# Recurrence phase: the residual, normalised input and beta sum moves from GpSimd to TensorE accumulation in the spare half of the PSUM banks that hold the turned-back states

A Trainium2 kernel in raw Bass, reviewed for correctness before it was run.

## The reference

~~~python
import numpy as np
import jax
import jax.numpy as jnp
def _softmax(x, axis=-1):
    return jax.nn.softmax(x, axis=axis)
def _gelu(x):
    return jax.nn.gelu(x, approximate=True)
def _silu(x):
    return jax.nn.silu(x)
def _sigmoid(x):
    return jax.nn.sigmoid(x)
def _layernorm(x, axis=-1, eps=1e-05):
    m = jnp.mean(x, axis=axis, keepdims=True)
    v = jnp.var(x, axis=axis, keepdims=True)
    return (x - m) / jnp.sqrt(v + eps)
def _scatter_add(tgt, idx, src, axis=0):
    return tgt.at[idx].add(src)
def _segment_sum(src, seg, n):
    return jax.ops.segment_sum(src, seg, n)
kernel_name = 'mk_hybrid_d1_jaxref_r8_083d00'
def setup_inputs(seed: int=0):
    np.random.seed(seed)
    _w = jnp.asarray
    def _L0_attn_a_setup():
        import jax, jax.numpy as jnp
        import numpy as np
        B, S, E, H, ML = (4, 128, 128, 16, 256)
        HD = E // H
        def _layernorm(x, g, b, eps=1e-05):
            m = x.mean(-1, keepdims=True)
            v = ((x - m) ** 2).mean(-1, keepdims=True)
            return (x - m) * jax.lax.rsqrt(v + eps) * g + b
        def _causal_mask(size, rel_pos):
            flipped = jnp.flip(rel_pos[:, :size], -1)
            neg_inf = jnp.full((rel_pos.shape[0], size), -jnp.inf, rel_pos.dtype)
            padded = jnp.concatenate([flipped, neg_inf], axis=-1)
            idx = jnp.arange(size)[None, :] - jnp.arange(size)[:, None] + size - 1
            return padded[:, idx]
        key = jax.random.key(seed)
        ks = jax.random.split(key, 8)
        s = 0.02
        return {'x': jax.random.normal(ks[0], (B, S, E), dtype=jnp.float32), 'rel_pos': jax.random.normal(ks[1], (H, ML), dtype=jnp.float32), 'in_proj_w': jax.random.normal(ks[2], (3 * E, E), dtype=jnp.float32) * s, 'in_proj_b': jnp.zeros((3 * E,), jnp.float32), 'out_w': jax.random.normal(ks[3], (E, E), dtype=jnp.float32) * s, 'out_b': jnp.zeros((E,), jnp.float32), 'w1': jax.random.normal(ks[4], (4 * E, E), dtype=jnp.float32) * s, 'b1': jnp.zeros((4 * E,), jnp.float32), 'w2': jax.random.normal(ks[5], (E, 4 * E), dtype=jnp.float32) * s, 'b2': jnp.zeros((E,), jnp.float32), 'ln1_g': jnp.ones((E,), jnp.float32), 'ln1_b': jnp.zeros((E,), jnp.float32), 'ln2_g': jnp.ones((E,), jnp.float32), 'ln2_b': jnp.zeros((E,), jnp.float32)}
    _L0_attn_a_in = _L0_attn_a_setup()
    def _L0_attn_b_setup():
        import jax, jax.numpy as jnp
        import numpy as np
        B, T, D, H = (8, 512, 128, 128)
        LN_EPS = 1e-05
        def _log_g(a):
            return jnp.where(a >= 0, jnp.log(jax.nn.relu(a) + 0.5), -jax.nn.softplus(-a))
        def _reference_tuple_inner(x, Wz, bz, Wh, bh, gamma, beta):
            k = jnp.einsum('btd,dh->bth', x, Wz) + bz
            log_coeffs = -jax.nn.softplus(k)
            log_z = -jax.nn.softplus(-k)
            log_tilde_h = _log_g(jnp.einsum('btd,dh->bth', x, Wh) + bh)
            log_values = log_z + log_tilde_h
            a_star = jnp.cumsum(log_coeffs, axis=1)
            log_h = a_star + jax.lax.cumlogsumexp(log_values - a_star, axis=1)
            h = jnp.exp(log_h)
            mean = jnp.mean(h, axis=-1, keepdims=True)
            var = jnp.mean(jnp.square(h - mean), axis=-1, keepdims=True)
            out = (h - mean) * jax.lax.rsqrt(var + LN_EPS) * gamma + beta
            out = out + x
            hidden = h[:, -1]
            return (out, hidden)
        key = jax.random.key(seed)
        ks = jax.random.split(key, 3)
        x = jax.random.normal(ks[0], (B, T, D), dtype=jnp.float32)
        Wz = jax.random.normal(ks[1], (D, H), dtype=jnp.float32) / np.sqrt(D)
        Wh = jax.random.normal(ks[2], (D, H), dtype=jnp.float32) / np.sqrt(D)
        bz = jnp.zeros((H,), dtype=jnp.float32)
        bh = jnp.zeros((H,), dtype=jnp.float32)
        gamma = jnp.ones((H,), dtype=jnp.float32)
        beta = jnp.zeros((H,), dtype=jnp.float32)
        return {'x': x, 'Wz': Wz, 'bz': bz, 'Wh': Wh, 'bh': bh, 'gamma': gamma, 'beta': beta}
    _L0_attn_b_in = _L0_attn_b_setup()
    def _L0_ffn_setup():
        import jax, jax.numpy as jnp
        import numpy as np
        D_MODEL, D_FF, N_EXPERTS, TOP_K = (128, 256, 8, 2)
        B, S = (2, 256)
        key = jax.random.key(seed)
        ks = jax.random.split(key, 6)
        sd = 1.0 / np.sqrt(D_MODEL)
        sf = 1.0 / np.sqrt(D_FF)
        return {'x': jax.random.normal(ks[0], (B, S, D_MODEL), jnp.float32), 'router_w': jax.random.normal(ks[1], (N_EXPERTS, D_MODEL), jnp.float32) * sd, 'gate_w': jax.random.normal(ks[2], (N_EXPERTS, D_MODEL, D_FF), jnp.float32) * sd, 'gate_b': jnp.zeros((N_EXPERTS, D_FF), jnp.float32), 'up_w': jax.random.normal(ks[3], (N_EXPERTS, D_MODEL, D_FF), jnp.float32) * sd, 'up_b': jnp.zeros((N_EXPERTS, D_FF), jnp.float32), 'down_w': jax.random.normal(ks[4], (N_EXPERTS, D_FF, D_MODEL), jnp.float32) * sf, 'down_b': jnp.zeros((N_EXPERTS, D_MODEL), jnp.float32)}
    _L0_ffn_in = _L0_ffn_setup()
    _d = {'L0_attn_a_x': _L0_attn_a_in['x'], 'L0_attn_a_rel_pos': _L0_attn_a_in['rel_pos'], 'L0_attn_a_in_proj_w': _L0_attn_a_in['in_proj_w'], 'L0_attn_a_in_proj_b': _L0_attn_a_in['in_proj_b'], 'L0_attn_a_out_w': _L0_attn_a_in['out_w'], 'L0_attn_a_out_b': _L0_attn_a_in['out_b'], 'L0_attn_a_w1': _L0_attn_a_in['w1'], 'L0_attn_a_b1': _L0_attn_a_in['b1'], 'L0_attn_a_w2': _L0_attn_a_in['w2'], 'L0_attn_a_b2': _L0_attn_a_in['b2'], 'L0_attn_a_ln1_g': _L0_attn_a_in['ln1_g'], 'L0_attn_a_ln1_b': _L0_attn_a_in['ln1_b'], 'L0_attn_a_ln2_g': _L0_attn_a_in['ln2_g'], 'L0_attn_a_ln2_b': _L0_attn_a_in['ln2_b'], 'L0_attn_b_Wz': _L0_attn_b_in['Wz'], 'L0_attn_b_bz': _L0_attn_b_in['bz'], 'L0_attn_b_Wh': _L0_attn_b_in['Wh'], 'L0_attn_b_bh': _L0_attn_b_in['bh'], 'L0_attn_b_gamma': _L0_attn_b_in['gamma'], 'L0_attn_b_beta': _L0_attn_b_in['beta'], 'L0_ffn_router_w': _L0_ffn_in['router_w'], 'L0_ffn_gate_w': _L0_ffn_in['gate_w'], 'L0_ffn_gate_b': _L0_ffn_in['gate_b'], 'L0_ffn_up_w': _L0_ffn_in['up_w'], 'L0_ffn_up_b': _L0_ffn_in['up_b'], 'L0_ffn_down_w': _L0_ffn_in['down_w'], 'L0_ffn_down_b': _L0_ffn_in['down_b']}
    _x0 = _d['L0_attn_a_x']
    _d['L0_attn_a_x'] = jax.random.normal(jax.random.fold_in(jax.random.key(seed), 1), (32, 256, 128), dtype=_x0.dtype)
    del _x0
    return _d
def reference(L0_attn_a_x, L0_attn_a_rel_pos, L0_attn_a_in_proj_w, L0_attn_a_in_proj_b, L0_attn_a_out_w, L0_attn_a_out_b, L0_attn_a_w1, L0_attn_a_b1, L0_attn_a_w2, L0_attn_a_b2, L0_attn_a_ln1_g, L0_attn_a_ln1_b, L0_attn_a_ln2_g, L0_attn_a_ln2_b, L0_attn_b_Wz, L0_attn_b_bz, L0_attn_b_Wh, L0_attn_b_bh, L0_attn_b_gamma, L0_attn_b_beta, L0_ffn_router_w, L0_ffn_gate_w, L0_ffn_gate_b, L0_ffn_up_w, L0_ffn_up_b, L0_ffn_down_w, L0_ffn_down_b):
    def _L0_attn_a_ref(x, rel_pos, in_proj_w, in_proj_b, out_w, out_b, w1, b1, w2, b2, ln1_g, ln1_b, ln2_g, ln2_b):
        import jax, jax.numpy as jnp
        import numpy as np
        B, S, E, H, ML = (4, 128, 128, 16, 256)
        HD = E // H
        def _layernorm(x, g, b, eps=1e-05):
            m = x.mean(-1, keepdims=True)
            v = ((x - m) ** 2).mean(-1, keepdims=True)
            return (x - m) * jax.lax.rsqrt(v + eps) * g + b
        def _causal_mask(size, rel_pos):
            flipped = jnp.flip(rel_pos[:, :size], -1)
            neg_inf = jnp.full((rel_pos.shape[0], size), -jnp.inf, rel_pos.dtype)
            padded = jnp.concatenate([flipped, neg_inf], axis=-1)
            idx = jnp.arange(size)[None, :] - jnp.arange(size)[:, None] + size - 1
            return padded[:, idx]
        b, s, e = x.shape
        xn = _layernorm(x, ln1_g, ln1_b)
        qkv = xn @ in_proj_w.T + in_proj_b
        q, k, v = jnp.split(qkv, 3, axis=-1)
        q = q.reshape(b, s, H, HD).transpose(0, 2, 1, 3)
        k = k.reshape(b, s, H, HD).transpose(0, 2, 1, 3)
        v = v.reshape(b, s, H, HD).transpose(0, 2, 1, 3)
        mask = _causal_mask(s, rel_pos)
        scores = jnp.einsum('bhqd,bhkd->bhqk', q, k) / np.sqrt(HD) + mask[None]
        attn = jax.nn.softmax(scores, axis=-1)
        o = jnp.einsum('bhqk,bhkd->bhqd', attn, v)
        o = o.transpose(0, 2, 1, 3).reshape(b, s, e)
        att_out = o @ out_w.T + out_b
        x = x + att_out
        xm = _layernorm(x, ln2_g, ln2_b)
        mlp = jax.nn.relu(xm @ w1.T + b1) @ w2.T + b2
        return x + mlp
    def _L0_attn_b_ref(x, Wz, bz, Wh, bh, gamma, beta):
        import jax, jax.numpy as jnp
        import numpy as np
        B, T, D, H = (8, 512, 128, 128)
        LN_EPS = 1e-05
        def _log_g(a):
            return jnp.where(a >= 0, jnp.log(jax.nn.relu(a) + 0.5), -jax.nn.softplus(-a))
        def _reference_tuple_inner(x, Wz, bz, Wh, bh, gamma, beta):
            k = jnp.einsum('btd,dh->bth', x, Wz) + bz
            log_coeffs = -jax.nn.softplus(k)
            log_z = -jax.nn.softplus(-k)
            log_tilde_h = _log_g(jnp.einsum('btd,dh->bth', x, Wh) + bh)
            log_values = log_z + log_tilde_h
            a_star = jnp.cumsum(log_coeffs, axis=1)
            log_h = a_star + jax.lax.cumlogsumexp(log_values - a_star, axis=1)
            h = jnp.exp(log_h)
            mean = jnp.mean(h, axis=-1, keepdims=True)
            var = jnp.mean(jnp.square(h - mean), axis=-1, keepdims=True)
            out = (h - mean) * jax.lax.rsqrt(var + LN_EPS) * gamma + beta
            out = out + x
            hidden = h[:, -1]
            return (out, hidden)
        return _reference_tuple_inner(x, Wz, bz, Wh, bh, gamma, beta)[0]
    def _L0_ffn_ref(x, router_w, gate_w, gate_b, up_w, up_b, down_w, down_b):
        import jax, jax.numpy as jnp
        import numpy as np
        D_MODEL, D_FF, N_EXPERTS, TOP_K = (128, 256, 8, 2)
        B, S = (2, 256)
        b, s, d = x.shape
        xf = x.reshape(b * s, d)
        n = xf.shape[0]
        router_logits = xf @ router_w.T
        probs = jax.nn.softmax(router_logits, axis=-1)
        topv, topi = jax.lax.top_k(probs, TOP_K)
        mask = jnp.zeros_like(probs).at[jnp.arange(n)[:, None], topi].set(1.0)
        probs = probs * mask
        probs = probs / (probs.sum(axis=-1, keepdims=True) + 1e-09)
        g = jnp.einsum('nd,edf->nef', xf, gate_w) + gate_b
        u = jnp.einsum('nd,edf->nef', xf, up_w) + up_b
        h = jax.nn.silu(g) * u
        expert_out = jnp.einsum('nef,efd->ned', h, down_w) + down_b
        y = jnp.einsum('ne,ned->nd', probs, expert_out)
        return y.reshape(b, s, d)
    x = L0_attn_a_x
    x = x + _L0_attn_a_ref(_layernorm(x, axis=-1), L0_attn_a_rel_pos, L0_attn_a_in_proj_w, L0_attn_a_in_proj_b, L0_attn_a_out_w, L0_attn_a_out_b, L0_attn_a_w1, L0_attn_a_b1, L0_attn_a_w2, L0_attn_a_b2, L0_attn_a_ln1_g, L0_attn_a_ln1_b, L0_attn_a_ln2_g, L0_attn_a_ln2_b)
    x = x + _L0_ffn_ref(_layernorm(x, axis=-1), L0_ffn_router_w, L0_ffn_gate_w, L0_ffn_gate_b, L0_ffn_up_w, L0_ffn_up_b, L0_ffn_down_w, L0_ffn_down_b)
    x = x + _L0_attn_b_ref(_layernorm(x, axis=-1), L0_attn_b_Wz, L0_attn_b_bz, L0_attn_b_Wh, L0_attn_b_bh, L0_attn_b_gamma, L0_attn_b_beta)
    x = x + _L0_ffn_ref(_layernorm(x, axis=-1), L0_ffn_router_w, L0_ffn_gate_w, L0_ffn_gate_b, L0_ffn_up_w, L0_ffn_up_b, L0_ffn_down_w, L0_ffn_down_b)
    return x
_drawn_inputs = setup_inputs
def setup_inputs(seed=0):
    import zlib
    import numpy as np
    out = dict(_drawn_inputs(seed))
    spreads = {'L0_attn_a_in_proj_b': (0.0, 0.351),
     'L0_attn_a_out_b': (0.0, 0.1),
     'L0_attn_a_b1': (0.0, 0.1),
     'L0_attn_a_b2': (0.0, 0.1),
     'L0_attn_a_ln1_g': (1.0, 0.6),
     'L0_attn_a_ln1_b': (0.0, 0.67),
     'L0_attn_a_ln2_g': (1.0, 0.6),
     'L0_attn_a_ln2_b': (0.0, 0.574),
     'L0_attn_b_bz': (0.0, 0.438),
     'L0_attn_b_bh': (0.0, 0.1),
     'L0_attn_b_gamma': (1.0, 0.2),
     'L0_attn_b_beta': (0.0, 0.1),
     'L0_ffn_gate_b': (0.0, 0.1),
     'L0_ffn_up_b': (0.0, 0.1),
     'L0_ffn_down_b': (0.0, 0.1)}
    factors = {'L0_attn_a_rel_pos': 4.726, 'L0_attn_a_in_proj_w': 3.751}
    for name, (base, spread) in spreads.items():
        noise = np.random.default_rng([zlib.crc32(name.encode()), seed]).standard_normal(out[name].shape)
        drawn = base * np.exp(spread * noise) if base else spread * noise
        out[name] = jnp.asarray(drawn.astype(out[name].dtype))
    for name, factor in factors.items():
        out[name] = (out[name] * factor).astype(out[name].dtype)
    return out
~~~

## The kernel before

This version passed the check below.

Parts that the change does not touch are left out, as marked.

~~~python
import concourse.bass as bass
from concourse import mybir
from contextlib import ExitStack, contextmanager
F32 = mybir.dt.float32
F32R = mybir.dt.float32r
BF16 = mybir.dt.bfloat16
F16 = mybir.dt.float16
I32 = mybir.dt.int32
ALU = mybir.AluOpType
ACT = mybir.ActivationFunctionType
AXX = mybir.AxisListType.X
P = 128
EPS = 1e-5
MASKED = -1.0e30
class Chain:
    def __init__(self, engine, semaphore):
        self.engine, self.semaphore, self.base, self.n = engine, semaphore, 0, 0
    def start(self, base):
        self.base, self.n = base, 0
    def mark(self, instruction):
        self.n += 1
        instruction.then_inc(self.semaphore, 1)
# ... lines 23 to 35 left out
def phase(nc):
    made = []
    def sem(name):
        made.append(nc.alloc_semaphore(name=name))
# ... lines 40 to 59 left out
def build(nc, ins, out):
    s = Shapes(ins["L0_attn_a_x"], ins["L0_attn_a_rel_pos"], ins["L0_attn_a_w1"], ins["L0_ffn_gate_w"])
    assert s.E == P and s.QT == 2 and s.H == 16 and s.HD == 8 and s.NE == 8
    with ExitStack() as kept:
        xres = kept.enter_context(nc.sbuf_tensor("xres", [P, s.TILES, s.E], F32))
        ident = kept.enter_context(nc.sbuf_tensor("ident", [P, P], F32))
        identb = kept.enter_context(nc.sbuf_tensor("identb", [P, P], BF16))
        w = {name: kept.enter_context(nc.sbuf_tensor(name, shape, dt)) for name, shape, dt in (
# ... lines 68 to 71 left out
        shares = [kept.enter_context(nc.sbuf_tensor(f"share{i}", [P, 2, s.TILES], F32)) for i in range(2)]
        slots_dram = nc.dram_tensor("expert_rows", (s.NE * s.CAP + s.NE * P, s.ROW), F32, kind="Internal").ap()
        choice_dram = nc.dram_tensor("choice_rows", (2 * s.N + 2 * s.NE * P, s.E), F32, kind="Internal").ap()
        with ExitStack() as mem:
            attention(nc, mem, s, ins, xres, ident, identb, w, shares[0], slots_dram)
        with ExitStack() as mem:
            expert_weights(nc, mem, s, ins, w, slots_dram)
            run_dispatched(nc, s, "first_", ident, w, slots_dram, choice_dram)
            recurrence(nc, s, ins, xres, ident, w, shares, slots_dram, choice_dram)
            run_dispatched(nc, s, "second_", ident, w, slots_dram, choice_dram)
        combine(nc, s, xres, shares[1], choice_dram, out)
class Dispatch:
    def __init__(self, nc, ctx, s, tag, w, share, depth):
        self.nc, self.s, self.w, self.share, self.last = nc, s, w, share, 0
        def sb(name, shape, dt=F32):
            return ctx.enter_context(nc.sbuf_tensor(tag + name, shape, dt))
        NE = s.NE
# ... lines 89 to 168 left out
    def labels(self, ring):
        E = self.s.E
# ... lines 171 to 178 left out
def slot_tables(nc, ctx, s, tag, w):
    def sb(name, shape, dt=F32):
        return ctx.enter_context(nc.sbuf_tensor(tag + name, shape, dt))
    NE, ST, V = s.NE, s.SLOT_TILES, nc.vector
# ... lines 183 to 215 left out
def attention(nc, ctx, s, ins, xres, ident, identb, w, share, slots_dram):
    H, HD, FF, B = s.H, s.HD, s.FF, s.B
    LANE = 32
    PAIRS = H // 2
    SLOTS = LANE // HD
    VW = 32
    RING = 3
    QUADS = H // 4
    BK = 3 * P
    ON_PE = ()
    ON_DVE = tuple(j for j in range(PAIRS) if j not in ON_PE)
    def sb(name, shape, dt=F32):
        return ctx.enter_context(nc.sbuf_tensor(name, shape, dt))
    def sem(name):
        return ctx.enter_context(nc.semaphore(name))
# ... lines 231 to 236 left out
    DEPTH = 8
# ... lines 238 to 256 left out
    with ExitStack() as c2:
        def sb2(name, shape, dt=F32):
            return c2.enter_context(nc.sbuf_tensor(name, shape, dt))
        def sem2(name):
            return c2.enter_context(nc.semaphore(name))
# ... lines 262 to 274 left out
        pw = [c2.enter_context(nc.psum_tensor(f"pw{i}", [P, 512], F32)) for i in range(4)]
        scratch = nc.dram_tensor("rel_padded", (H, 3 * P), F32, kind="Internal").ap()
# ... lines 277 to 284 left out
        NLOADS = 17
# ... lines 286 to 294 left out
        with nc.Block() as block:
# ... lines 296 to 340 left out
            def _(pool):
                ch = Chain(pool, gchain)
                nc.gpsimd.memset(relpad[:], MASKED).then_inc(padded, 1)
                ch.step(nc.gpsimd.memset(ident[:], 0.0))
                ch.step(nc.gpsimd.affine_select(out=ident[:], in_=ident[:], compare_op=ALU.not_equal, fill=1.0,
                                                base=0, pattern=[[-1, P]], channel_multiplier=1))
                ch.step(nc.gpsimd.memset(anti[:], 0.0))
# ... lines 348 to 371 left out
            def _(dve):
                ch = Chain(dve, vchain)
                dve.wait_ge(filled, 1)
                ch.step(nc.vector.tensor_copy(identb[:], ident[:]))
                ch.step(nc.vector.tensor_copy(identr[:], ident[:]))
                dve.wait_ge(loaded, 16 * (NLOADS + 1))
                ch.step(nc.vector.memset(ones[:], 1.0))
# ... lines 379 to 421 left out
            def _(pe):
                pe.wait_ge(loaded, 16 * (NLOADS + 1))
                pe.wait_ge(filled, 2)
                for c in range(4):
                    last = nc.tensor.transpose(pw[0][:, c * P:(c + 1) * P], wrow[:, c, :], ident[:])
                last.then_inc(full, 1)
                for c in range(4):
                    nc.tensor.transpose(pw[1][:, c * P:(c + 1) * P], wrow[:, 4 + c, :], ident[:])
                for c in range(4):
                    last = nc.tensor.transpose(pw[2][:, c * P:(c + 1) * P], w2row[:, c * P:(c + 1) * P], ident[:])
                last.then_inc(full, 1)
                pe.wait_ge(taken, 2)
                nc.tensor.transpose(pw[3][:, s.E:s.E + s.NE], rrow[:], ident[0:s.NE, 0:s.NE])
                for c in range(3):
                    nc.tensor.matmul(pw[0][:, FF // P + c:FF // P + c + 1], wqkv[:, c * s.E:(c + 1) * s.E], gcol[:, 1:2],
# ... lines 437 to 481 left out
    score_banks = ctx.enter_context(nc.psum_tensor("score_banks", [P, 2, 512], F32))
    max_banks = ctx.enter_context(nc.psum_tensor("max_banks", [P, 2, 512], F32))
    bankTW = ctx.enter_context(nc.psum_tensor("bankTW", [P, 2, 512], F32))
    bankO = ctx.enter_context(nc.psum_tensor("bankO", [P, 2, 512], F32))
# ... lines 486 to 505 left out
    FIRST, FULL = -3, 10
    T_USES = {"xmT": 2, "up": 2, "ot": 1, "row": 4, "oT": 1, "max": -1, "project": -3}
    W_USES = {"project": -2, "up": 2, "ot": 1, "router": 4, "norm": -3, "rank": 7, "att": 1, "down": 2}
# ... lines 509 to 519 left out
    BODIES = range(FIRST, B + FULL)
    OFF_PE = tuple(j for j in range(PAIRS) if j not in ON_PE)
# ... lines 522 to 532 left out
    UPPER, LOWER = ((0, 1), (0, 2)), (2, 1)
    COPIES = 2 * 3 + 1
    def rows(h):
        return slice(LANE * (h % 4), LANE * (h % 4 + 1))
    def heads(t):
        return t.rearrange("p t (h d) -> p (t h) d", d=HD)
    def tiles(b):
        return xres[:, bass.ds(2 * b, 2), :]
    def tile(b, t):
        return xres[:, bass.ds(2 * b + t, 1), :].rearrange("p a e -> p (a e)")
    with nc.Block() as block:
        @block.tensor
        def _(pe):
# ... lines 546 to 553 left out
            def norm_T(c):
# ... lines 555 to 558 left out
                for t in range(2):
                    last = nc.tensor.transpose(bankW(t * P, (t + 1) * P), xn[:, t, :], ident[:])
                last.then_inc(W_full, 1)
            def project_q(c):
# ... lines 563 to 576 left out
            def max_T(c, n):
# ... lines 578 to 580 left out
                takeT("max", c)
                nc.tensor.transpose(bankTW[0:H, 0, 0:P], mx[:, n, :, 2], ident[:])
                nc.tensor.transpose(bankTW[0:H, 0, P:2 * P], mq[:], ident[:]).then_inc(T_full, 1)
            def scores_for_max(c, n, j):
                if not exists(c):
# ... lines 586 to 651 left out
            def turn(c):
# ... lines 653 to 656 left out
                for g in range(QUADS):
                    lo = (g % 2) * 2 * P
                    last = nc.tensor.transpose(bankT(g * P, (g + 1) * P), outT[:, g // 2, lo:lo + P], ident[:])
                last.then_inc(T_full, 1)
                takeW("ot", c)
                for g in range(QUADS):
                    lo = (g % 2) * 2 * P + P
                    last = nc.tensor.transpose(bankW(g * P, (g + 1) * P), outT[:, g // 2, lo:lo + P], ident[:])
                last.then_inc(W_full, 1)
            def out_T(c):
# ... lines 667 to 670 left out
                for t in range(2):
                    last = nc.tensor.transpose(bankT(t * P, (t + 1) * P), onrm[:, t, :], ident[:])
                last.then_inc(T_full, 1)
            def out_proj(c):
# ... lines 675 to 682 left out
            def mlp_T(c):
# ... lines 684 to 687 left out
                for t in range(2):
                    last = nc.tensor.transpose(bankT(t * P, (t + 1) * P), xm[:, t, :], ident[:])
                last.then_inc(T_full, 1)
            def mlp_up_0(c):
# ... lines 692 to 725 left out
            def row_T(c):
# ... lines 727 to 730 left out
                for t in range(2):
                    last = nc.tensor.transpose(bankT(t * P, (t + 1) * P), d.rows[:, c % DEPTH, t, 0:s.E], ident[:])
                last.then_inc(T_full, 1)
            def router(c):
# ... lines 735 to 789 left out
        def _(dve):
# ... lines 791 to 886 left out
            def finish(c):
# ... lines 888 to 890 left out
                dve.wait_ge(ysum_ready, c + 1)
                nc.vector.tensor_tensor(tiles(c).rearrange("p t e -> p (t e)"), bankW(0, 2 * P),
                                        ysum[:].rearrange("p t e -> p (t e)"), ALU.add).then_inc(W_free, 1)
            def take_low_xm(c):
# ... lines 895 to 1207 left out
        def _(pool):
# ... lines 1209 to 1228 left out
            def normed_input(c, n):
# ... lines 1230 to 1236 left out
                last.then_inc(xl_ready, 1)
            def normed(c, n):
                if not exists(c):
                    return
# ... lines 1241 to 1311 left out
            def body(b, n):
# ... lines 1313 to 1326 left out
                biased_input(b - 1)
                normed(b, n)
                normed_input(b + 2, before)
                residuals(b - 1)
# ... lines 1331 to 1337 left out
def expert_weights(nc, ctx, s, ins, w, slots_dram):
    NE, EF, E = s.NE, s.EF, s.E
    NF = EF // P
    def sb(name, shape, dt=F32):
        return ctx.enter_context(nc.sbuf_tensor(name, shape, dt))
# ... lines 1343 to 1345 left out
    with ExitStack() as c2:
        def sb2(name, shape, dt=F32):
            return c2.enter_context(nc.sbuf_tensor(name, shape, dt))
        def sem2(name):
            return c2.enter_context(nc.semaphore(name))
# ... lines 1351 to 1403 left out
def run_dispatched(nc, s, tag, ident, w, slots_dram, choice_dram):
    NE, EF, E, ST = s.NE, s.EF, s.E, s.SLOT_TILES
    NF = EF // P
    U = s.BODY
    G = 8
    expert = w["expert"]
    assert ST % U == 0 and NE == 8
    with phase(nc) as (ctx, new_sem):
        def sb(name, shape, dt=F32):
            return ctx.enter_context(nc.sbuf_tensor(tag + name, shape, dt))
        def sem(name):
            return new_sem(tag + name)
        def pb(name):
            return [ctx.enter_context(nc.psum_tensor(f"{tag}{name}{i}", [P, 512], F32)) for i in range(2)]
# ... lines 1418 to 1422 left out
        yo = sb("yo", [P, 4, E])
        bx, bgu, bh, by = pb("bx"), pb("bgu"), pb("bh"), pb("by")
        arrived = [sem(f"rows_arrived{i}") for i in range(G)]
        stored = [sem(f"rows_stored{i}") for i in range(4)]
# ... lines 1427 to 1432 left out
        with nc.Block() as block:
# ... lines 1434 to 1444 left out
            def _(pe):
                def transpose_x(i, u, n):
                    pe.wait_ge(arrived[u % G], n)
                    if not isinstance(i, int) or i >= 2:
                        pe.wait_ge(lo_done, i - 1)
                    nc.tensor.transpose(bx[u % 2][:, 0:P], xg[:, u % G, 0:E], ident[:]).then_inc(xT_full, 1)
                def gate_up(i, u, e):
                    if not isinstance(i, int) or i >= 2:
# ... lines 1453 to 1462 left out
                def transpose_h(i, u):
# ... lines 1464 to 1466 left out
                    for f in range(NF):
                        last = nc.tensor.transpose(bh[u % 2][:, f * P:(f + 1) * P], hid[:, u % 4, f * P:(f + 1) * P], ident[:])
                    last.then_inc(hT_full, 1)
                def down(i, u, e):
# ... lines 1471 to 1503 left out
            def _(act):
# ... lines 1505 to 1514 left out
                def take_h(i, u):
                    act.wait_ge(hT_full, i + 1)
                    if not isinstance(i, int) or i >= 2:
                        act.wait_ge(y_full, i - 1)
                    nc.scalar.copy(hT[:, u % 2, :, :], bh[u % 2][:, 0:EF].rearrange("p (f q) -> p f q", f=NF)).then_inc(hT_done, 1)
                def steps(i, u):
                    if not isinstance(i, int) or i >= 3:
# ... lines 1522 to 1581 left out
def combine(nc, s, xres, share, choice_dram, out):
    E, TILES, N = s.E, s.TILES, s.N
    C, U = 4, 4
    CHUNKS = TILES // C
    with phase(nc) as (ctx, sem):
        rows = ctx.enter_context(nc.sbuf_tensor("c_rows", [P, U, 2, C, E], F32))
# ... lines 1588 to 1624 left out
def recurrence(nc, s, ins, xres, ident, w, shares, slots_dram, choice_dram):
    E, B, S, NE = s.E, s.B, s.S, s.NE
    share = shares[0]
    DEPTH = 8
    with phase(nc) as (ctx, sem):
        def sb(name, shape, dt=F32):
            return ctx.enter_context(nc.sbuf_tensor(name, shape, dt))
# ... lines 1632 to 1635 left out
        cols = sb("z_cols", [P, 3])
        gamma, beta = sb("gamma", [P, 2, E]), sb("beta", [P, 2, E])
        half = sb("z_half", [P, 6])
        stats, mv = sb("z_stats", [P, 2, 6, 6]), sb("z_mv", [P, 2, 6, 2])
# ... lines 1640 to 1642 left out
        tables = slot_tables(nc, ctx, s, "second_", w)
        xl = sb("z_xl", [P, 2, 2, E])
        xT = sb("z_xT", [P, 2, 2 * P])
        keep, z, sg = sb("z_keep", [P, 2, S]), sb("z_gate", [P, 2, S]), sb("z_sig", [P, 2, S])
        relu, val, hs = sb("z_relu", [P, 2, S]), sb("z_val", [P, S]), sb("z_h", [P, 2, S])
        nh = sb("z_nh", [P, 2, E])
        bx = [ctx.enter_context(nc.psum_tensor(f"zx{i}", [P, 512], F32)) for i in range(2)]
        bk = [ctx.enter_context(nc.psum_tensor(f"zk{i}", [P, 512], F32)) for i in range(2)]
        bh = [ctx.enter_context(nc.psum_tensor(f"zh{i}", [P, 512], F32)) for i in range(2)]
        bd = ctx.enter_context(nc.psum_tensor("d_bx", [P, 512], F32))
        br = ctx.enter_context(nc.psum_tensor("d_logits_bank", [P, 512], F32))
        ranks = br[:, 64:64 + 5 * NE]
        loaded, setup = sem("z_loaded"), sem("z_setup")
        zn, out_normed = sb("z_zn", [P, 2, 2, E]), sem("z_outputs_normed")
        shifted, d_normed, d_x_full, d_x_taken, d_logits_full, d_logits_taken = (
            sem("d_shifted"), sem("d_normed"), sem("d_xT_full"), sem("d_xT_taken"), sem("d_logits_full"), sem("d_logits_taken"))
        d_compared, d_exped, d_chosen, d_ranked, d_placed, d_relabelled = (
            sem("d_compared"), sem("d_exped"), sem("d_chosen"), sem("d_ranked"), sem("d_placed"), sem("d_relabelled"))
        moved, tabled, padded = sem("d_base_moved"), sem("d_tabled"), sem("d_padded")
        scattered = [[sem(f"d_scattered{k}_{g}") for g in range(2)] for k in range(2)]
        ready, rooted, normed, x_full, x_taken, k_full = (sem("z_arg_ready"), sem("z_rooted"), sem("z_normed"),
                                                          sem("z_xT_full"), sem("z_xT_taken"), sem("z_k_full"))
        gates, scanned, h_full, based, done = (sem("z_gates"), sem("z_scanned"), sem("z_h_full"), sem("z_based"),
                                               sem("z_done"))
        chain, gchain = sem("z_vector_steps"), sem("z_gpsimd_steps")
        def col(name):
            return ins[name].rearrange("(p a) -> p a", a=1)
        def row(name):
            t = ins[name]
            return bass.AP(tensor=t.tensor, offset=t.offset, ap=[[0, P], [1, E]])
        with nc.Block() as block:
            @block.sync
            def _(sp):
                for dst, src in ((wz[:], ins["L0_attn_b_Wz"]), (wh[:], ins["L0_attn_b_Wh"]), (cols[:, 0:1], col("L0_attn_b_bz")),
                                 (cols[:, 1:2], col("L0_attn_b_bh")), (gamma[:, 0, :], row("L0_attn_b_gamma")),
                                 (gamma[:, 1, :], row("L0_attn_b_gamma")), (beta[:, 0, :], row("L0_attn_b_beta")),
                                 (beta[:, 1, :], row("L0_attn_b_beta"))):
                    sp.dma_start(dst, src).then_inc(loaded, 16)
                sp.wait_ge(loaded, 128)
            @block.vector
            def _(dve):
                dve.wait_ge(loaded, 128)
                nc.vector.tensor_copy(w["base"][:], w["caps"][:])
                nc.vector.memset(d.rows[:], 0.0)
                nc.vector.tensor_scalar(cols[:, 2:3], cols[:, 0:1], -1.0, None, ALU.mult).then_inc(setup, 1)
                nc.vector.memset(stats[:], 1.0).then_inc(setup, 1)
                nc.vector.memset(half[:], -0.5).then_inc(setup, 1)
        def tile(b, t):
            return xres[:, 2 * b + t, :]
        def tiles(b):
            return xres[:, 2 * b:2 * b + 2, :].rearrange("p t e -> p (t e)")
        def flat(t):
            return t.rearrange("p t e -> p (t e)")
        LAST = B + 6
        def enters(i):
            return i < B
        def scans(i):
            return 1 <= i <= B
        def ends(i):
            return 2 <= i <= B + 1
        def sends(i):
            return 3 <= i <= B + 2
        def chosen_in(i):
            return (i - 5) // 2 if i % 2 == 1 and 5 <= i <= B + 3 else None
        def placed_in(i):
            return (i - 6) // 2 if i % 2 == 0 and 6 <= i <= B + 4 else None
        with nc.Block() as block:
            @block.vector
            def _(dve):
                ch = Chain(dve, chain)
                def combine_rows(b, q):
                    for k in range(2):
                        dve.wait_ge(arrived[2 * q + k], 16 * (b // 2 + 1))
                        for t in range(2):
                            if k == 1:
                                dve.wait_ge(first_added, b * 2 + t + 1)
                            nc.vector.scalar_tensor_tensor(
                                tile(b, t), rows[:, q, k, t, :], share[:, k, 2 * b + t:2 * b + t + 1], tile(b, t), ALU.mult, ALU.add
                            ).then_inc((first_added, added)[k], 1)
                def statistics(i, q):
                    if ends(i):
                        dve.wait_ge(h_full, i - 1)
                        for t in range(2):
                            ch.mark(nc.vector.bn_stats(stats[:, q, 2 + t, :], bh[q][:, t * P:(t + 1) * P]))
                    if sends(i):
                        dve.wait_ge(done, i - 2)
                        for t in range(2):
                            ch.mark(nc.vector.bn_stats(stats[:, q, 4 + t, :], tile(i - 3, t)))
                    if enters(i):
                        combine_rows(i, q)
                        for t in range(2):
                            dve.wait_ge(added, i * 2 + t + 1)
                            ch.mark(nc.vector.bn_stats(stats[:, q, t, :], tile(i, t)))
                    ch.wait(ch.base + ch.n)
                    if sends(i - 2):
                        dve.wait_ge(d_normed, i - 4)
                    for t in range(6):
                        last = ch.mark(nc.vector.bn_aggr(mv[:, q, t, :], stats[:, q, t, :]))
                    ch.wait(last)
                    nc.vector.tensor_scalar(arg[:, q, :], mv[:, q, :, 1], 1.0, EPS, ALU.mult, ALU.add).then_inc(ready, 1)
                def shifts(i, q):
                    dve.wait_ge(rooted, i + 1)
                    nc.vector.scalar_tensor_tensor(shift[:, q, :], mv[:, q, :, 0], -1.0, rs[:, q, :], ALU.mult, ALU.mult
                                                   ).then_inc(shifted, 1)
                def scan(b, q):
                    dve.wait_ge(gates, b + 1)
                    ch.step(nc.vector.scalar_tensor_tensor(relu[:, q, :], sg[:, q, :], 0.5, relu[:, q, :], ALU.min, ALU.add))
                    ch.step(nc.vector.tensor_tensor(val[:], z[:, q, :], relu[:, q, :], ALU.mult))
                    nc.vector.tensor_tensor_scan(hs[:, q, :], keep[:, q, :], val[:], 0.0, ALU.mult, ALU.add).then_inc(scanned, 1)
                def finish(b, q):
                    dve.wait_ge(out_normed, b + 1)
                    ch.step(nc.vector.tensor_tensor(flat(nh[:]), flat(zn[:, q, :, :]), flat(gamma[:]), ALU.mult))
                    dve.wait_ge(based, b + 1)
                    last = nc.vector.tensor_tensor(tiles(b), flat(nh[:]), tiles(b), ALU.add)
                    last.then_inc(done, 1)
                def place(m):
                    dve.wait_ge(d_ranked, m + 1)
                    d.add_base(ch, ranks)
                    d.move_base(ranks).then_inc(moved, 1)
                    d.spread_places(ch)
                    d.sum_places(ch)
                    if m >= 2:
                        for k in range(2):
                            dve.wait_ge(scattered[k][m % 2], 64 * (m // 2))
                    dve.wait_ge(d_normed, 2 * m + 2)
                    d.label(2 * m % DEPTH, m)
                    d.pick_places(ch, m % 2).then_inc(d_placed, 1)
                def choose(m):
                    dve.wait_ge(d_exped, m + 1)
                    d.number_first(ch)
                    d.lowest(ch)
                    d.pick(ch, 0)
                    d.without_first(ch)
                    d.largest_left(ch)
                    d.equal_left(ch)
                    d.number_next(ch)
                    d.lowest(ch)
                    d.pick(ch, 1)
                    d.members(ch).then_inc(d_chosen, 1)
                    d.share_a(ch)
                    d.share_b(ch)
                    d.share_c(ch, m)
                    d.share_d(ch, m)
                for i in range(LAST):
                    q = i % 2
                    if i <= B + 2:
                        statistics(i, q)
                    if chosen_in(i) is not None:
                        dve.wait_ge(d_logits_taken, 2 * chosen_in(i) + 2)
                        d.largest(ch)
                        d.differences(ch).then_inc(d_compared, 1)
                    if scans(i):
                        scan(i - 1, 1 - q)
                    if i <= B + 2:
                        shifts(i, q)
                    if placed_in(i) is not None:
                        place(placed_in(i))
                    if chosen_in(i) is not None:
                        choose(chosen_in(i))
                    if ends(i):
                        finish(i - 2, q)
                dve.wait_ge(done, B)
                dve.wait_ge(moved, B // 2)
                tables(ch).then_inc(tabled, 1)
            @block.gpsimd
            def _(pool):
                ch = Chain(pool, gchain)
                def add_to_tiles(b, q):
                    pool.wait_ge(normed, b + 1)
                    ch.step(nc.gpsimd.tensor_tensor(tiles(b), flat(xl[:, q, :, :]), tiles(b), ALU.add))
                    pool.wait_ge(x_full, b + 1)
                    nc.gpsimd.tensor_tensor(tiles(b), tiles(b), flat(beta[:]), ALU.add).then_inc(based, 1)
                def scatter(m, k):
                    if k == 0:
                        pool.wait_ge(d_placed, m + 1)
                    else:
                        pool.wait_ge(scattered[0][m % 2], 64 * (m // 2 + 1))
                        d.relabel(2 * m % DEPTH, m).then_inc(d_relabelled, 1)
                        pool.wait_ge(d_relabelled, m + 1)
                    for t in range(4):
                        pool.indirect_dma_start(
                            slots_dram, bass.IndirectOffsetOnAxis(ap=d.index[:, m % 2, k, t:t + 1], axis=0),
                            d.rows[:, (2 * m + t // 2) % DEPTH, t % 2, :], None).then_inc(scattered[k][m % 2], 16)
                for i in range(LAST):
                    q = i % 2
                    if i <= B + 2:
                        pool.wait_ge(ready, i + 1)
                        if sends(i - 2):
                            pool.wait_ge(d_normed, i - 4)
                        nc.gpsimd.tensor_tensor(rs[:, q, :], arg[:, q, :], half[:], ALU.pow).then_inc(rooted, 1)
                    if i >= 7 and q == 1:
                        scatter((i - 7) // 2, 1)
                    if enters(i):
                        add_to_tiles(i, q)
                    if placed_in(i) is not None:
                        scatter(placed_in(i), 0)
                for k in range(2):
                    for g in range(2):
                        pool.wait_ge(scattered[k][g], 16 * B)
            @block.tensor
            def _(pe):
                def gates_of(b, q):
                    pe.wait_ge(normed, b + 1)
                    for t in range(2):
                        last = nc.tensor.transpose(bx[q][:, t * P:(t + 1) * P], xl[:, q, t, :], ident[:])
                    last.then_inc(x_full, 1)
                    pe.wait_ge(x_taken, b + 1)
                    if b >= 2:
                        pe.wait_ge(scanned, b - 1)
                    nc.tensor.matmul(bk[q][:, 0:S], wz[:], xT[:, q, :], start=True, stop=True)
                    nc.tensor.matmul(bk[q][:, S:2 * S], wh[:], xT[:, q, :], start=True, stop=True).then_inc(k_full, 1)
                def back(b, q):
                    pe.wait_ge(scanned, b + 1)
                    if b >= 2:
                        pe.wait_ge(done, b - 1)
                    for t in range(2):
                        last = nc.tensor.transpose(bh[q][:, t * P:(t + 1) * P], hs[:, q, t * P:(t + 1) * P], ident[:])
                    last.then_inc(h_full, 1)
                def turn(b):
                    pe.wait_ge(d_normed, b + 1)
                    if b >= 1:
                        pe.wait_ge(d_x_taken, b)
                    for t in range(2):
                        last = nc.tensor.transpose(bd[:, t * P:(t + 1) * P], d.rows[:, b % DEPTH, t, 0:E], ident[:])
                    last.then_inc(d_x_full, 1)
                def router(b, ranked):
                    pe.wait_ge(d_x_taken, b + 1)
                    if b >= 1:
                        pe.wait_ge(d_logits_taken, b)
                    if ranked:
                        pe.wait_ge(moved, ranked)
                    for t in range(2):
                        at = (2 * (b % 2) + t) * NE
                        last = nc.tensor.matmul(br[:, at:at + NE], dT[:, t * P:(t + 1) * P], w["router"][:], start=True, stop=True)
                    last.then_inc(d_logits_full, 1)
                ranked = 0
                for i in range(LAST):
                    q = i % 2
                    if placed_in(i) is not None:
                        pe.wait_ge(d_chosen, ranked + 1)
                        pe.wait_ge(d_logits_taken, min(2 * ranked + 3, B))
                        d.rank(ranks).then_inc(d_ranked, 1)
                        ranked += 1
                    if scans(i):
                        back(i - 1, 1 - q)
                    if enters(i):
                        gates_of(i, q)
                    if sends(i):
                        turn(i - 3)
                        router(i - 3, ranked)
            @block.scalar
            def _(act):
                def normalise(b, q):
                    act.wait_ge(shifted, b + 1)
                    if b >= 2:
                        act.wait_ge(based, b - 1)
                    for t in range(2):
                        last = nc.scalar.activation(xl[:, q, t, :], tile(b, t), ACT.Identity, bias=shift[:, q, t:t + 1],
                                                    scale=rs[:, q, t:t + 1])
                    last.then_inc(normed, 1)
                def chunk(b, q):
                    act.wait_ge(x_full, b + 1)
                    if b >= 2:
                        act.wait_ge(scanned, b - 1)
                    nc.scalar.copy(xT[:, q, :], bx[q][:, 0:2 * P]).then_inc(x_taken, 1)
                    act.wait_ge(k_full, b + 1)
                    nc.scalar.activation(z[:, q, :], bk[q][:, 0:S], ACT.Sigmoid, bias=cols[:, 0:1])
                    nc.scalar.activation(keep[:, q, :], bk[q][:, 0:S], ACT.Sigmoid, bias=cols[:, 2:3], scale=-1.0)
                    nc.scalar.activation(sg[:, q, :], bk[q][:, S:2 * S], ACT.Sigmoid, bias=cols[:, 1:2])
                    nc.scalar.activation(relu[:, q, :], bk[q][:, S:2 * S], ACT.Relu, bias=cols[:, 1:2]).then_inc(gates, 1)
                def take_logits(b):
                    act.wait_ge(d_logits_full, b + 1)
                    if b % 2 == 0 and b >= 2:
                        act.wait_ge(d_compared, b // 2)
                    at = 2 * (b % 2)
                    nc.scalar.copy(d.logits[:, at:at + 2, :].rearrange("p t e -> p (t e)"), br[:, at * NE:(at + 2) * NE]
                                   ).then_inc(d_logits_taken, 1)
                def norm_outputs(b, q):
                    act.wait_ge(shifted, b + 3)
                    act.wait_ge(h_full, b + 1)
                    for t in range(2):
                        last = nc.scalar.activation(zn[:, q, t, :], bh[q][:, t * P:(t + 1) * P], ACT.Identity,
                                                    bias=shift[:, q, 2 + t:3 + t], scale=rs[:, q, 2 + t:3 + t])
                    last.then_inc(out_normed, 1)
                def apply(b, q):
                    act.wait_ge(shifted, b + 4)
                    act.wait_ge(done, b + 1)
                    if b >= DEPTH:
                        g = (b - DEPTH) // 2
                        for k in range(2):
                            act.wait_ge(scattered[k][g % 2], 64 * (g // 2 + 1))
                    for t in range(2):
                        last = nc.scalar.activation(d.rows[:, b % DEPTH, t, 0:E], tile(b, t), ACT.Identity,
                                                    bias=shift[:, q, 4 + t:5 + t], scale=rs[:, q, 4 + t:5 + t])
                    last.then_inc(d_normed, 1)
                def take(b):
                    act.wait_ge(d_x_full, b + 1)
                    if b >= 1:
                        act.wait_ge(d_logits_full, b)
                    nc.scalar.copy(dT[:], bd[:, 0:2 * P]).then_inc(d_x_taken, 1)
                for i in range(LAST):
                    q = i % 2
                    if sends(i - 1):
                        take_logits(i - 4)
                    if chosen_in(i) is not None:
                        act.wait_ge(d_compared, chosen_in(i) + 1)
                        nc.scalar.activation(d.ex[:], d.dif[:], ACT.Exp).then_inc(d_exped, 1)
                    if enters(i):
                        normalise(i, q)
                    if ends(i):
                        norm_outputs(i - 2, q)
                    if sends(i):
                        apply(i - 3, q)
                    if enters(i):
                        chunk(i, q)
                    if sends(i):
                        take(i - 3)
                act.wait_ge(tabled, 1)
                pad_rows(act, s, w, slots_dram, range(NE // 2), padded)
                act.wait_ge(padded, 16 * NE)
            @block.sync
            def _(sp):
                for b in range(B):
                    q = b % 2
                    if b >= 2:
                        sp.wait_ge(added, 2 * b - 2)
                    for k in range(2):
                        sp.dma_start(rows[:, q, k, :, :], choice_dram[k * s.N + b * S:k * s.N + (b + 1) * S, :].rearrange(
                            "(t p) e -> p t e", p=P)).then_inc(arrived[2 * q + k], 16)
# ... lines 1972 to 1974 left out
_INS = ["L0_attn_a_x", "L0_attn_a_rel_pos", "L0_attn_a_in_proj_w", "L0_attn_a_in_proj_b", "L0_attn_a_out_w",
# ... lines 1976 to 1979 left out
def kernel(**inputs):
# ... lines 1981 to 1986 left out
    for name in _INS:
        a = _np.ascontiguousarray(inputs[name])
        arrays[f"in_{name}"] = a
        args[name] = nc.dram_tensor(f"in_{name}", a.shape, _mybir.dt.from_np(a.dtype), kind="ExternalInput").ap()
    shape = inputs["L0_attn_a_x"].shape
    out = nc.dram_tensor("out", shape, _mybir.dt.float32, kind="ExternalOutput").ap()
# ... lines 1993 to 1996 left out
~~~

## The change

The recurrence adds the residual tile, its normalised copy and beta to the normalised output. GpSimd did the first two adds in place on `xres`; now three identity matmuls in `back` accumulate them in `bh[q][:, 2 * P:4 * P]`, the unused half of the bank that receives the transposed states. `finish` then adds that sum to `nh` straight from PSUM and writes the residual tile once. This takes two slow elementwise passes per body off GpSimd and keeps `based` as the signal that the sum is ready.

~~~diff
--- before.py
+++ after.py
@@ -1752,9 +1752,9 @@
                 def finish(b, q):
                     dve.wait_ge(out_normed, b + 1)
                     ch.step(nc.vector.tensor_tensor(flat(nh[:]), flat(zn[:, q, :, :]), flat(gamma[:]), ALU.mult))
                     dve.wait_ge(based, b + 1)
-                    last = nc.vector.tensor_tensor(tiles(b), flat(nh[:]), tiles(b), ALU.add)
+                    last = nc.vector.tensor_tensor(tiles(b), flat(nh[:]), bh[q][:, 2 * P:4 * P], ALU.add)
                     last.then_inc(done, 1)
                 def place(m):
                     dve.wait_ge(d_ranked, m + 1)
                     d.add_base(ch, ranks)
@@ -1806,13 +1806,8 @@
                 tables(ch).then_inc(tabled, 1)
             @block.gpsimd
             def _(pool):
                 ch = Chain(pool, gchain)
-                def add_to_tiles(b, q):
-                    pool.wait_ge(normed, b + 1)
-                    ch.step(nc.gpsimd.tensor_tensor(tiles(b), flat(xl[:, q, :, :]), tiles(b), ALU.add))
-                    pool.wait_ge(x_full, b + 1)
-                    nc.gpsimd.tensor_tensor(tiles(b), tiles(b), flat(beta[:]), ALU.add).then_inc(based, 1)
                 def scatter(m, k):
                     if k == 0:
                         pool.wait_ge(d_placed, m + 1)
                     else:
@@ -1831,10 +1826,8 @@
                             pool.wait_ge(d_normed, i - 4)
                         nc.gpsimd.tensor_tensor(rs[:, q, :], arg[:, q, :], half[:], ALU.pow).then_inc(rooted, 1)
                     if i >= 7 and q == 1:
                         scatter((i - 7) // 2, 1)
-                    if enters(i):
-                        add_to_tiles(i, q)
                     if placed_in(i) is not None:
                         scatter(placed_in(i), 0)
                 for k in range(2):
                     for g in range(2):
@@ -1857,8 +1850,11 @@
                         pe.wait_ge(done, b - 1)
                     for t in range(2):
                         last = nc.tensor.transpose(bh[q][:, t * P:(t + 1) * P], hs[:, q, t * P:(t + 1) * P], ident[:])
                     last.then_inc(h_full, 1)
+                    for k, x in enumerate((tiles(b), flat(xl[:, q, :, :]), flat(beta[:]))):
+                        last = nc.tensor.matmul(bh[q][:, 2 * P:4 * P], ident[:], x, start=(k == 0), stop=(k == 2))
+                    last.then_inc(based, 1)
                 def turn(b):
                     pe.wait_ge(d_normed, b + 1)
                     if b >= 1:
                         pe.wait_ge(d_x_taken, b)
~~~

## The check

The check is the build for the chip, then a run in the instruction-level simulator with its race detector on. The run must end, and the outputs must be finite and agree with the reference within bounds. The ways it can end:

A. it passes
B. a data race: two accesses to the same memory (SBUF, PSUM or DRAM) that nothing orders, a PSUM bank conflict among them
C. a semaphore race: a wait that different increments can meet, or an increment or clear that is not ordered with a wait and can change what the wait sees
D. deadlock or hang: instructions wait on each other for ever, whether the build finds the cycle, the simulator stops, or the run times out
E. NaN or inf turns up in an output or on the way
F. wrong values: finite, but they differ from the reference by more than the check allows
G. a read of memory that was never written or still holds another tile's data, or an access out of bounds
H. the build refuses the kernel: no space, an operand or instruction that the hardware rules do not allow, or a check of the builder such as low-precision accumulation
I. the chip stops the program with an error

## The review, before the run

**Riskiest: bank `bh[q]` between PE and DVE.**
Each `bh[i]` is `[P, 512]` F32, so it is exactly one PSUM bank. `back(b, q)` writes columns 0:256 with two transposes and signals `last.then_inc(h_full, 1)`. Only after that signal does it issue three matmuls into columns 256:512 of the same bank, on all 128 partitions.

`h_full` used to mean that PE had finished with the bank. It now fires while three writes to that bank are still to come.

The first reader is `statistics` at i = b + 2. It does `dve.wait_ge(h_full, i - 1)`, which is b + 1, and then runs `bn_stats` on `bh[q][:, t * P:(t + 1) * P]`. The bytes differ from those the matmuls write, but the bank and all four quadrants are the same. The Trainium skill's page on PSUM says that TensorE writing and VectorE reading one bank and quadrant together is a collision even at disjoint columns, and that guarding must be by bank.

Could something else order the two?
- On DVE, `based` reaching b + 1 is awaited only in `finish(b)`, later in the same iteration.
- The preceding `finish(b - 1)` waits for `based` of b, which covers only `back(b - 1)`.
- `scan(b + 1)` waits for `gates`. Through `k_full` and `x_full` that does imply PE has passed `back(b)`, but `scan` comes after `statistics` in the loop body.
- `done`, `added` and `arrived` do not involve these matmuls.

So nothing orders them.

Trip b = 0 with numbers: DVE at i = 1 runs `scan(0)`, which raises `scanned` to 1, then the small `shifts(1)`. There is no `place`, `choose` or `finish` yet. At i = 2 it blocks on `h_full >= 1`. PE raises it on the second transpose and goes on to three 256-column fp32 matmuls with no wait between. DVE starts `bn_stats` on `bh[0]` at that moment, so the accesses overlap in time as well as lacking an order.

**ACT on the same bank.**
`norm_outputs(b)` waits for `shifted >= b + 3`. For b < B - 1 that follows `scan(b + 1)`, and so the matmuls. For b = B - 1 there is no later scan, so it is also unordered.

**The kernel's own discipline.**
Bank `br` holds logits and `ranks` at disjoint columns. The code still adds `pe.wait_ge(moved, ranked)` and `pe.wait_ge(d_logits_taken, min(2 * ranked + 3, B))`. Those waits serialise the whole bank. The new matmuls have no counterpart.

**Checked and safe.**
- Reuse of `bh[q]`: `back(b + 2)` waits for `done >= b + 1`. That follows ACT's read through `out_normed`, and `finish`'s own PSUM read.
- `xl[:, q]`: `normalise(b + 2)` waits for `based >= b + 1`, now raised after both PE readers.
- `tiles(b)`: PE reads it after `scanned`, which follows `added` and ACT's `normalise`. `finish` overwrites it after `based`.
- `rs` without the removed `normed` wait on Pool: for i >= 5 `d_normed` covers the reuse. For i = 2 to 4, `ready` follows `scan(i - 2)`, which follows `gates` and hence `normalise(i - 2)`.
- Counts: `based` gets B increments from one engine, and every wait is at most B.
- Deadlock: `normalise(b)` needs `back(b - 2)` from PE iteration b - 1, which needs `scan(b - 2)` and `done >= b - 3`. Both come earlier, so no cycle.
- Accumulation: `start=(k == 0)` clears bits, not data, so the transposed states in 0:256 survive. The group closes before the next transpose.
- Shapes: output `[128, 256]` fits columns 256:512. Operands are F32, and `finish` has only one PSUM input.
- Numerics: the same four terms are summed, three of them through an identity. `beta` is loaded in the earlier block.

Least trust: the `h_full` increment placed before the matmuls into the same bank. Signalling `h_full` after the last matmul would close it.

A 9%, B 82%, C 1%, D 2%, E 1%, F 2%, G 1%, H 1%, I 1%
Forecast: B

## The result

The version failed with a data race.

~~~text
PsumBankConflict: PSUM bank conflict (core 0): DVE READ(zh0) and the earlier PE WRITE(zh0) both use PSUM bank 4, partitions 0-31, and nothing orders them: the earlier instruction is PE instruction #7422 and engine DVE is only synchronized with PE instructions through #7419. Two engines may not access one 2048-byte PSUM bank within the same 32-partition quadrant at the same time, reads included and whether or not their bytes overlap (here partitions 0-127 on PE and 0-127 on DVE): the bank is one single-ported RAM per partition and the hardware does not arbitrate. On trn2 the NEFF runs to completion and NRT reports TRAINIUM_NC_ERROR_TYPE_PSUM_COLLISION (NRT_EXEC_COMPLETED_WITH_ERR, code 1004), a colliding read can return corrupted data and a colliding Activation or DVE write is mostly dropped; measured for every pairing of a PE write, an Activation read or write and a DVE read or write in one block, clean across quadrants and across banks. Order the two with a semaphore wait, or put them on different banks. (neuron-cc's scheduler fences such pairs, in a pass concourse does not run; Tile serializes the accesses to each PSUM bank.)
Prior Instruction I-22870 :  PE Matmult out=[dt.float32@zh0_set+256:[[512, 128], [1, 256]]] in=[dt.float32@beta_set:[[256, 128], [1, 256]], dt.float32@ident_set:[[128, 128], [1, 128]]] start_tensor_calc=False stop_tensor_calc=True tile_size=(128, 128) tile_position=(0, 0)  update:S[z_based]++1
Current Instruction I-20224 : DVE BNStats wait:S[z_h_full]>=1 out=[dt.float32@z_stats_set+12:[[72, 128], [1, 6]]] in=[dt.float32@zh0_set:[[512, 128], [1, 128]]]  update:S[z_vector_steps]++1
~~~

## The repair

A later version passed the same check. Against the failing version:

~~~diff
--- before.py
+++ after.py
@@ -1656,19 +1656,19 @@
         zn, out_normed = sb("z_zn", [P, 2, 2, E]), sem("z_outputs_normed")
         shifted, d_normed, d_x_full, d_x_taken, d_logits_full, d_logits_taken = (
             sem("d_shifted"), sem("d_normed"), sem("d_xT_full"), sem("d_xT_taken"), sem("d_logits_full"), sem("d_logits_taken"))
         d_compared, d_exped, d_chosen, d_ranked, d_placed, d_relabelled = (
             sem("d_compared"), sem("d_exped"), sem("d_chosen"), sem("d_ranked"), sem("d_placed"), sem("d_relabelled"))
         moved, tabled, padded = sem("d_base_moved"), sem("d_tabled"), sem("d_padded")
         scattered = [[sem(f"d_scattered{k}_{g}") for g in range(2)] for k in range(2)]
         ready, rooted, normed, x_full, x_taken, k_full = (sem("z_arg_ready"), sem("z_rooted"), sem("z_normed"),
                                                           sem("z_xT_full"), sem("z_xT_taken"), sem("z_k_full"))
-        gates, scanned, h_full, based, done = (sem("z_gates"), sem("z_scanned"), sem("z_h_full"), sem("z_based"),
+        gates, scanned, h_full, done = (sem("z_gates"), sem("z_scanned"), sem("z_h_full"),
                                                sem("z_done"))
         chain, gchain = sem("z_vector_steps"), sem("z_gpsimd_steps")
         def col(name):
             return ins[name].rearrange("(p a) -> p a", a=1)
         def row(name):
             t = ins[name]
             return bass.AP(tensor=t.tensor, offset=t.offset, ap=[[0, P], [1, E]])
         with nc.Block() as block:
             @block.sync
@@ -1746,19 +1746,18 @@
                                                    ).then_inc(shifted, 1)
                 def scan(b, q):
                     dve.wait_ge(gates, b + 1)
                     ch.step(nc.vector.scalar_tensor_tensor(relu[:, q, :], sg[:, q, :], 0.5, relu[:, q, :], ALU.min, ALU.add))
                     ch.step(nc.vector.tensor_tensor(val[:], z[:, q, :], relu[:, q, :], ALU.mult))
                     nc.vector.tensor_tensor_scan(hs[:, q, :], keep[:, q, :], val[:], 0.0, ALU.mult, ALU.add).then_inc(scanned, 1)
                 def finish(b, q):
                     dve.wait_ge(out_normed, b + 1)
                     ch.step(nc.vector.tensor_tensor(flat(nh[:]), flat(zn[:, q, :, :]), flat(gamma[:]), ALU.mult))
-                    dve.wait_ge(based, b + 1)
                     last = nc.vector.tensor_tensor(tiles(b), flat(nh[:]), bh[q][:, 2 * P:4 * P], ALU.add)
                     last.then_inc(done, 1)
                 def place(m):
                     dve.wait_ge(d_ranked, m + 1)
                     d.add_base(ch, ranks)
                     d.move_base(ranks).then_inc(moved, 1)
                     d.spread_places(ch)
                     d.sum_places(ch)
                     if m >= 2:
@@ -1844,22 +1843,21 @@
                         pe.wait_ge(scanned, b - 1)
                     nc.tensor.matmul(bk[q][:, 0:S], wz[:], xT[:, q, :], start=True, stop=True)
                     nc.tensor.matmul(bk[q][:, S:2 * S], wh[:], xT[:, q, :], start=True, stop=True).then_inc(k_full, 1)
                 def back(b, q):
                     pe.wait_ge(scanned, b + 1)
                     if b >= 2:
                         pe.wait_ge(done, b - 1)
                     for t in range(2):
                         last = nc.tensor.transpose(bh[q][:, t * P:(t + 1) * P], hs[:, q, t * P:(t + 1) * P], ident[:])
-                    last.then_inc(h_full, 1)
                     for k, x in enumerate((tiles(b), flat(xl[:, q, :, :]), flat(beta[:]))):
                         last = nc.tensor.matmul(bh[q][:, 2 * P:4 * P], ident[:], x, start=(k == 0), stop=(k == 2))
-                    last.then_inc(based, 1)
+                    last.then_inc(h_full, 1)
                 def turn(b):
                     pe.wait_ge(d_normed, b + 1)
                     if b >= 1:
                         pe.wait_ge(d_x_taken, b)
                     for t in range(2):
                         last = nc.tensor.transpose(bd[:, t * P:(t + 1) * P], d.rows[:, b % DEPTH, t, 0:E], ident[:])
                     last.then_inc(d_x_full, 1)
                 def router(b, ranked):
                     pe.wait_ge(d_x_taken, b + 1)
@@ -1885,19 +1883,19 @@
                         gates_of(i, q)
                     if sends(i):
                         turn(i - 3)
                         router(i - 3, ranked)
             @block.scalar
             def _(act):
                 def normalise(b, q):
                     act.wait_ge(shifted, b + 1)
                     if b >= 2:
-                        act.wait_ge(based, b - 1)
+                        act.wait_ge(h_full, b - 1)
                     for t in range(2):
                         last = nc.scalar.activation(xl[:, q, t, :], tile(b, t), ACT.Identity, bias=shift[:, q, t:t + 1],
                                                     scale=rs[:, q, t:t + 1])
                     last.then_inc(normed, 1)
                 def chunk(b, q):
                     act.wait_ge(x_full, b + 1)
                     if b >= 2:
                         act.wait_ge(scanned, b - 1)
                     nc.scalar.copy(xT[:, q, :], bx[q][:, 0:2 * P]).then_inc(x_taken, 1)
~~~

## Which parts matter

Each of these was run through the same check:

- only the part of the repair at lines 1755 to 1755 (from `dve.wait_ge(based, b + 1)`) of the failing version: failed with a data race, as before
- only the part of the repair at lines 1853 to 1856 (from `last.then_inc(h_full, 1)`) of the failing version: deadlocked ("DeadlockException: Deadlock detected! / simulate(): machine quiescent with 14 timeline(s) still parked — deadlock: /   core 0 I-20256: parked on SemWait { wait: SyncWait { sync_type: semaphore, id: 170, ant_name: Some("z_outputs_normed"), wait_mode: sem_ge_imm, wait_value: Some(1), wait_reg: None }, receive_overhead_ns: 7 }")
- only the part of the repair at lines 1894 to 1894 (from `act.wait_ge(based, b - 1)`) of the failing version: failed with a data race, as before
- the repair without its part at lines 1665 to 1665 (from `gates, scanned, h_full, based, done = (sem("z_gates"), sem("z_scanned"`) of the failing version: passed the check

## Why

**The fault.** In `back`, the line `last.then_inc(h_full, 1)` sits on the second transpose into `bh[q]`. Three matmuls into `bh[q][:, 2 * P:4 * P]` follow it. A `[P, 512]` F32 tensor is one 2048-byte bank per partition, so transposes and matmuls share one bank on all 128 partitions.

In the version before, `h_full` meant that PE had finished with that bank. After the change it is raised with three writes still to come. Their completion is marked by `based`, which the first reader does not wait for.

**Order of events.** The tool names the reader as a BNStats with `wait:S[z_h_full]>=1`, writing `z_stats_set+12`. In `statistics` the wait is `dve.wait_ge(h_full, i - 1)`, so i = 2 and b = 0. Offset 12 is row 2 of `stats` at q = 0, so t = 0.

- PE runs `back(0, 0)`: two transposes, `h_full` to 1, then the three matmuls.
- DVE has passed `scan(0)` and `shifts(1)` and enters `statistics(2, 0)`. It is released at `h_full` = 1 and reads `zh0`.
- The prior instruction in the message is the matmul with beta as input, `start_tensor_calc=False stop_tensor_calc=True`, updating `z_based`. That is k = 2, the third matmul.

The message says that DVE is synchronised with PE through #7419 and that the matmul is #7422. The gap of three fits the three matmuls after the signalling transpose.

The only direct wait of DVE on `based` is in `finish`, later in the same iteration. No earlier wait of DVE covers the three matmuls of `back(0)`. The bytes read are columns 0:128 and those written are 256:512, so this is a bank conflict and not an overlap of bytes.

**What cures it.** The cure is moving the `h_full` increment to the last matmul (lines 1853 to 1856). DVE `statistics` and ACT `norm_outputs` both wait for `h_full`, so both now follow every PE write to the bank. This adds a real order. It does not merely silence the check.

That part also drops the increment of `based`, so it cannot stand alone. Run alone, it deadlocked. On ACT, `normalise(2)` comes before `norm_outputs(0)` in trip i = 2. By the code it stops at `act.wait_ge(based, b - 1)`, which needs 1 and which nothing raises any more. DVE reaches `finish(0)` and stops at `act`'s output, `out_normed` = 1, which is the parked wait the tool prints.

Line 1894 lets `normalise` wait for `h_full` instead. This still protects `xl[:, q]`, because `h_full` now follows the matmul that reads it. Line 1755 removes the wait in `finish`. That is sound because `out_normed >= b + 1` follows ACT's wait for `h_full >= b + 1`. Each of these two lines alone left the race as before.

Removing the name `based` at line 1665 has nothing to do with the fault: the repair without it passed.

**What is not settled.** Moving `h_full` while keeping `based` was not run, nor whether one matmul may carry both increments. The repair without line 1755 was not run either. By the code, `finish` would then wait for ever on `based` if its name is kept, and would use an undefined name if line 1665 is changed too. The message names only the DVE pair. By the code, ACT's read in `norm_outputs(b)` was already ordered: in the trip before, ACT waits for `x_full` in `chunk(b + 1)` or, for b = B - 1, for `d_x_full` in `take(B - 3)`, and PE raises both after the matmuls of `back(b)`.

## On a chip

It can do harm on a chip: the Trainium skill's page on PSUM reports that a TensorE write and a VectorE read of one bank and quadrant collide even at disjoint columns, the run ends with status 1004, and the read can return wrong data, which here would spoil the layer-norm statistics. By the code a reader already waiting is released just as the three matmuls start, so overlap is likely, but no chip run of this kernel is shown.

## The review in hindsight

The forecast was right. What decided it was asking what `h_full` still promised after the change: "It now fires while three writes to that bank are still to come." The review then tested other chains that might order the pair and found that DVE awaits `based` only in `finish`, and that `scan(b + 1)` comes after `statistics`. Its trip count, i = 2 with `h_full >= 1` on `bh[0]`, is the pair in the tool's message.

One claim is wrong. The review calls ACT's read in `norm_outputs(B - 1)` unordered, but `take(B - 3)` in the trip before waits for `d_x_full`, which PE raises in `turn(B - 3)` after `back(B - 1)`.

One sentence is thin. "Signalling `h_full` after the last matmul would close it" does not say what becomes of `based`, which occupied that same instruction and was still awaited in `normalise` and `finish`. The run of lines 1853 to 1856 alone moved the signal, dropped `based`, and deadlocked. The review should have said that `based` must either stay or have both waits replaced or removed.

## What to carry to other kernels

When writes are added to an unused part of a PSUM bank, find every semaphore whose increment used to mean that the writer had finished with the bank. Move that increment after the last new write, even if the columns are disjoint, because the guard is per bank and quadrant. When two signals are merged into one, change every wait on the dropped signal in the same edit: a wait left behind never ends, as the run of one part of the repair showed.
